# A change to a kernel

A Trainium2 kernel in raw Bass. Each change is traced through the code before it is run; then its result is given, and at the end why.

## The inputs

From the reference program:

~~~python
kernel_name = 'mk_prb_d1_jaxref_r4_b30741'
_drawn_inputs = setup_inputs
def setup_inputs(seed: int=0):
    np.random.seed(seed)
    _w = jnp.asarray
    def _L0_attn_setup():
        import jax, jax.numpy as jnp
        import numpy as np
        import math
        D_MODEL = 256
        NUM_HEADS = 16
        def alibi_slopes(num_heads):
            x = (2 ** 8) ** (1.0 / num_heads)
            return jnp.array([1.0 / x ** (i + 1) for i in range(num_heads)], dtype=jnp.float32)
        key = jax.random.key(seed)
        k1, k2 = jax.random.split(key)
        x = jax.random.normal(k1, (4, 512, D_MODEL), dtype=jnp.float32)
        W_kqv = jax.random.normal(k2, (3 * D_MODEL, D_MODEL), dtype=jnp.float32) * (1.0 / math.sqrt(D_MODEL))
        return {'x': x, 'W_kqv': W_kqv}
    _L0_attn_in = _L0_attn_setup()
    def _L0_ffn_setup():
        import jax, jax.numpy as jnp
        import numpy as np
        B, S, D = (1, 512, 256)
        E, K, F = (8, 2, 352)
        NS = 2
        SCALE = 2.5
        def _swiglu_mlp(x, wg, wu, wd):
            return jax.nn.silu(x @ wg) * (x @ wu) @ wd
        key = jax.random.key(seed)
        ks = jax.random.split(key, 8)
        s = 0.02
        return {'hidden_states': jax.random.normal(ks[0], (B, S, D), jnp.float32), 'gate_w': jax.random.normal(ks[1], (E, D), jnp.float32) * s, 'w_gate': jax.random.normal(ks[2], (E, D, F), jnp.float32) * s, 'w_up': jax.random.normal(ks[3], (E, D, F), jnp.float32) * s, 'w_down': jax.random.normal(ks[4], (E, F, D), jnp.float32) * s, 'sw_gate': jax.random.normal(ks[5], (D, F * NS), jnp.float32) * s, 'sw_up': jax.random.normal(ks[6], (D, F * NS), jnp.float32) * s, 'sw_down': jax.random.normal(ks[7], (F * NS, D), jnp.float32) * s}
    _L0_ffn_in = _L0_ffn_setup()
    _d = {'L0_attn_x': _L0_attn_in['x'], 'L0_attn_W_kqv': _L0_attn_in['W_kqv'], 'L0_ffn_gate_w': _L0_ffn_in['gate_w'], 'L0_ffn_w_gate': _L0_ffn_in['w_gate'], 'L0_ffn_w_up': _L0_ffn_in['w_up'], 'L0_ffn_w_down': _L0_ffn_in['w_down'], 'L0_ffn_sw_gate': _L0_ffn_in['sw_gate'], 'L0_ffn_sw_up': _L0_ffn_in['sw_up'], 'L0_ffn_sw_down': _L0_ffn_in['sw_down']}
    _x0 = _d['L0_attn_x']
    _d['L0_attn_x'] = jax.random.normal(jax.random.fold_in(jax.random.key(seed), 1), (8, 1024, 256), dtype=_x0.dtype)
    del _x0
    return _d
def setup_inputs(seed=0):
    import zlib
    import numpy as np
    out = dict(_drawn_inputs(seed))
    spreads = {}
    factors = {}
    for name, (base, spread) in spreads.items():
        noise = np.random.default_rng([zlib.crc32(name.encode()), seed]).standard_normal(out[name].shape)
        drawn = base * np.exp(spread * noise) if base else spread * noise
        out[name] = jnp.asarray(drawn.astype(out[name].dtype))
    for name, factor in factors.items():
        out[name] = (out[name] * factor).astype(out[name].dtype)
    return out
~~~

## The kernel

This version passes the check below. Parts that the changes do not touch are left out, as marked.

~~~python
from contextlib import ExitStack
import numpy as np
import concourse.bass as bass
from concourse import mybir
F32 = mybir.dt.float32
F32R = mybir.dt.float32r
I32 = mybir.dt.int32
ALU = mybir.AluOpType
ACT = mybir.ActivationFunctionType
AX = mybir.AxisListType
ds = bass.ds
P = 128
B, S, D = 8, 1024, 256
T = B * S
H, HD = 16, 16
E, F = 8, 352
NS = 2
EA = E + NS
KD = D // P
FC = [128, 128, 96]
NBLK = T // P
TT = 512
TB = TT // P
NT = T // TT
MOE_TILES = 2 * T // P + E
EPS = 1e-5
ROUTE_SCALE = 2.5
GU = 2 * F
DN = len(FC) * D
GROUPS = B * H // 4
GH = 4
HQ = S // 2
NK = S // P
QR = 4 * HD
S1_ROWS = QR + 2
S2_ROWS = QR + 3
def hold(eng, sem, value, passed):
    eng.wait_ge(sem, value).then_inc(passed, 1)
class Chain:
    def __init__(self, eng, sem, base=0, passed=None):
        self.eng, self.sem, self.base, self.passed, self.k = eng, sem, base, passed, 0
    def link(self, ins):
        ins.then_inc(self.sem, 1)
        self.k += 1
        if self.passed is None:
            self.eng.wait_ge(self.sem, self.base + self.k)
        else:
            hold(self.eng, self.sem, self.base + self.k, self.passed)
def steps(eng, n, unroll, emit, apart=1, lead=1):
    turns = (n - lead - apart) // unroll
    for j in range(lead):
        emit(j, j % unroll, j // unroll, j == 0, False)
    with eng.Fori(0, turns) as i:
        for u in range(lead, lead + unroll):
            emit(i * unroll + u, u % unroll, i + u // unroll, False, False)
    for j in range(lead + turns * unroll, n):
        emit(j, j % unroll, j // unroll, False, j == n - 1)
def build(nc, x, wqkv, gate_wt, w_gate, w_up, w_down, sw_gate, sw_up, sw_down, ident_in, tri_in, ali, out):
    with ExitStack() as kernel_ctx:
        def dram(name, shape, dt=F32):
            return nc.dram_tensor(name, shape, dt, kind="Internal").ap()
# ... lines 62 to 71 left out
        def sb(name, shape, dt=F32):
            return kernel_ctx.enter_context(nc.sbuf_tensor(name, shape, dt))
        keep = dict(
            ctx=kernel_ctx,
            ident=sb("ident", [P, P]),
            logits=sb("logits", [P, NBLK * E]),
            pick=sb("pick", [P, 2, NBLK]),
            slot=sb("slot", [P, 2, NBLK]),
            count=sb("count", [P, E]),
            em8=sb("em8", [P, E]),
        )
        with ExitStack() as early_ctx:
            def sb(name, shape, dt=F32):
                return early_ctx.enter_context(nc.sbuf_tensor(name, shape, dt))
            keep.update(
                gu32=sb("gu32", [P, KD, GU]), dn32=sb("dn32", [P, DN]),
                shared_gu=[sb(f"shared_gu_{h}", [P, KD * NS * GU], F32R) for h in ("hi", "lo")],
                shared_dn=[sb(f"shared_dn_{h}", [P, NS * DN], F32R) for h in ("hi", "lo")],
                slot_i=sb("slot_i", [P, 2, NBLK], I32),
                token=sb("token", [P, NBLK], I32),
            )
            project(nc, keep, scratch, x, wqkv, gate_wt, sw_gate, sw_up, sw_down, ident_in, tri_in, ali)
            experts(nc, keep, scratch, x, w_gate, w_up, w_down)
        attend(nc, keep, scratch, out)
def split_expert(pool, g, keep, gu, dn, n_all, e, done, count):
    gu32, dn32 = keep["gu32"], keep["dn32"]
    wg = [w[:].rearrange("p (k e f) -> p k e f", k=KD, e=n_all)[:, :, e] for w in gu]
    dv = [([w[0:r, e * DN + c0:e * DN + c1] for w in dn], dn32[0:r, c0:c1])
          for r, c0, c1 in ((P, 0, 2 * D), (FC[2], 2 * D, 3 * D))]
    g.tensor_copy(wg[0], gu32[:]).then_inc(done, 1)
    for (hi, lo), src in dv:
        g.tensor_copy(hi, src).then_inc(done, 1)
    pool.wait_ge(done, count + 3)
    g.tensor_tensor(wg[1], gu32[:], wg[0].bitcast(F32), ALU.subtract).then_inc(done, 1)
    for (hi, lo), src in dv:
        g.tensor_tensor(lo, src, hi.bitcast(F32), ALU.subtract).then_inc(done, 1)
    pool.wait_ge(done, count + 6)
def load_expert(eng, keep, g, u, d, landed):
    gu32, dn32 = keep["gu32"], keep["dn32"]
    eng.dma_start(gu32[:, :, 0:F], g.rearrange("(k p) f -> p k f", p=P)).then_inc(landed, 16)
    eng.dma_start(gu32[:, :, F:2 * F], u.rearrange("(k p) f -> p k f", p=P)).then_inc(landed, 16)
    eng.dma_start(dn32[:, 0:2 * D].rearrange("p (c d) -> p c d", c=2),
                  d[0:2 * P].rearrange("(c p) d -> p c d", p=P)).then_inc(landed, 16)
    eng.dma_start(dn32[0:FC[2], 2 * D:3 * D], d[2 * P:F]).then_inc(landed, 16)
def stage(nc, ctx, keep):
    def sb(name, shape, dt=F32):
        return ctx.enter_context(nc.sbuf_tensor(name, shape, dt))
    def ps(name, shape, dt=F32):
        return ctx.enter_context(nc.psum_tensor(name, shape, dt))
    def sem(name):
        return keep["ctx"].enter_context(nc.semaphore(name))
    return sb, ps, sem
def project(nc, keep, scratch, x, wqkv, gate_wt, sw_gate, sw_up, sw_down, ident_in, tri_in, ali):
    with ExitStack() as ctx:
        sb, ps, sem = stage(nc, ctx, keep)
        ident, logits, pick, slot, count, em8 = (keep[k] for k in ("ident", "logits", "pick", "slot", "count", "em8"))
        w32 = sb("w32", [P, KD, 3 * D])
        w_hi, w_lo = sb("w_hi", [P, KD, 3 * D], F32R), sb("w_lo", [P, KD, 3 * D], F32R)
        g32 = sb("g32", [P, KD, E])
        g_hi, g_lo = sb("g_hi", [P, KD, E], F32R), sb("g_lo", [P, KD, E], F32R)
        tri, ones = sb("tri", [P, P]), sb("ones", [P, P])
        x_sb = [sb(f"x{i}", [P, TB, D]) for i in range(2)]
        xn = [sb(f"xn{i}", [P, TB, D]) for i in range(2)]
# ... lines 135 to 137 left out
        v_out = [sb(f"v_out{i}", [P, TB, D]) for i in range(2)]
# ... lines 139 to 141 left out
        top, chosen = sb("top", [P, NBLK]), sb("chosen", [P, 2, NBLK, E])
        both, carry, run = (sb(n, [P, E, NBLK]) for n in ("both", "carry", "run"))
        region = sb("region", [P, E])
        zeros = cmp_a[:].rearrange("p n e -> p (n e)").bitcast(I32)
        p_xt = ps("p_xt", [P, KD, TT])
        p_qk = [ps(f"p_qk{i}", [P, TT]) for i in range(2)]
        p_v = ps("p_v", [P, TB, D])
        p_g = ps("p_g", [P, TT])
        names = ("w_in ali_st const_in iota_done x_in0 x_in1 ve_ready pow_ready xn_ready xt_ps xt_hi_ok xt_lo_ok "
                 "qk_ps qk_hi_ok qk_lo_ok v_ps v_ok g_ps g_read m_ready cnt_ps "
                 "passed xn_st0 xn_st1 qk_st0 qk_st1 v_st0 v_st1 zero_st dve_ln dve_sel dve_pro pool_pro "
                 "sw_in split")
        s = {n: sem("a_" + n) for n in names.split()}
        block = ctx.enter_context(nc.Block())
        @block.sync
        def _(sp):
            sp.dma_start(w32[:], wqkv.rearrange("(k p) n -> p k n", p=P)).then_inc(s["w_in"], 16)
            sp.dma_start(g32[:], gate_wt.rearrange("(k p) e -> p k e", p=P)).then_inc(s["w_in"], 16)
            sp.dma_start(ident[:], ident_in).then_inc(s["const_in"], 16)
            sp.dma_start(tri[:], tri_in).then_inc(s["const_in"], 16)
            sp.dma_start(scratch["ali"], ali).then_inc(s["ali_st"], 16)
            for i in range(2):
                sp.sem_inc(s[f"qk_st{i}"], 16)
                sp.sem_inc(s[f"v_st{i}"], 16)
            vr = scratch["v"].rearrange("(n b p) d -> n p b d", p=P, b=TB)
            def load_shared(i):
                cols = slice(i * F, (i + 1) * F)
                load_expert(sp, keep, sw_gate[:, cols], sw_up[:, cols], sw_down[cols], s["sw_in"])
            def tile(n, u, turn, first, last):
                pick_n = (lambda a, m: a[m]) if isinstance(n, int) else (
                    lambda a, m: a[ds(m, 1)].rearrange("o p b d -> p (o b) d"))
                if first:
                    load_shared(0)
                sp.wait_ge(s["qk_lo_ok"], 4 * n + 4)
                for hl in range(2):
                    sp.dma_start(scratch["qk"][hl].rearrange("(c p) t -> p c t", p=P)[:, :, ds(n * TT, TT)],
                                 qk_out[u][:, hl].bitcast(F32)).then_inc(s[f"qk_st{u}"], 16)
                sp.wait_ge(s["v_ok"], n + 1)
                sp.dma_start(pick_n(vr, n), v_out[u][:]).then_inc(s[f"v_st{u}"], 16)
            steps(sp, NT, 2, tile, apart=2)
            sp.wait_ge(s["split"], 6)
            load_shared(1)
            for i in range(2):
                sp.wait_ge(s[f"xn_st{i}"], 16 * (NT // 2))
                sp.wait_ge(s[f"qk_st{i}"], 32 * (NT // 2) + 16)
                sp.wait_ge(s[f"v_st{i}"], 16 * (NT // 2 + 1))
            sp.wait_ge(s["ali_st"], 16)
            sp.wait_ge(s["zero_st"], 16)
        @block.gpsimd
        def _(pool):
# ... lines 192 to 195 left out
            def load(n, u):
                pool.dma_start(x_sb[u][:], at(xr, n)).then_inc(s[f"x_in{u}"], 16)
            def store(n, u):
                hold(pool, s["xn_ready"], n + 1, s["passed"])
                pool.dma_start(at(xnr, n), xn[u][:]).then_inc(s[f"xn_st{u}"], 16)
# ... lines 201 to 216 left out
            for n in range(2):
                power(n)
                store(n, n)
                load(n + 2, n)
            def tile(n, u, turn, first, last):
                if not (isinstance(n, int) and n + 2 >= NT):
                    power(n + 2)
                    store(n + 2, u)
                    if not (isinstance(n, int) and n + 4 >= NT):
                        load(n + 4, u)
            steps(pool, NT, 2, tile, apart=4)
            for i in range(NS):
                pool.wait_ge(s["sw_in"], 64 * (i + 1))
                split_expert(pool, g, keep, keep["shared_gu"], keep["shared_dn"], NS, i, s["split"], 6 * i)
        @block.vector
        def _(dve):
            v = nc.vector
            pro = Chain(dve, s["dve_pro"])
            dve.wait_ge(s["w_in"], 32)
            pro.link(v.tensor_copy(w_hi[:], w32[:]))
            pro.link(v.tensor_copy(g_hi[:], g32[:]))
            pro.link(v.tensor_tensor(w_lo[:], w32[:], w_hi[:].bitcast(F32), ALU.subtract))
            pro.link(v.tensor_tensor(g_lo[:], g32[:], g_hi[:].bitcast(F32), ALU.subtract))
            pro.link(v.memset(carry[:], 1.0))
            pro.link(v.memset(carry[:, :, 0:1], 0.0))
            dve.wait_ge(s["iota_done"], 5)
            LN_LINKS = 6
            def moments(n, u, turn):
                c = Chain(dve, s["dve_ln"], n * LN_LINKS, s["passed"])
                dve.wait_ge(s[f"x_in{u}"], 16 * (turn + 1))
                for b in range(TB):
                    last = v.bn_stats(stats[:, b], x_sb[u][:, b])
                c.link(last)
                for b in range(TB):
                    last = v.bn_aggr(mv[:, b], stats[:, b])
                c.link(last)
                v.tensor_scalar(ve[:], mv[:, :, 1], EPS, None, ALU.add).then_inc(s["ve_ready"], 1)
                return c
            def normalise(c, n, u, turn):
                dve.wait_ge(s["pow_ready"], n + 1)
                c.link(v.tensor_tensor(newt[:], root[:], root[:], ALU.mult))
                c.link(v.tensor_tensor(newt[:], newt[:], ve[:], ALU.mult))
                c.link(v.tensor_scalar(newt[:], newt[:], -0.5, 1.5, ALU.mult, ALU.add))
                c.link(v.tensor_tensor(newt[:], newt[:], root[:], ALU.mult))
                if not (isinstance(n, int) and n < 2):
                    dve.wait_ge(s[f"xn_st{u}"], 16 * turn)
                for b in range(TB):
                    last = v.tensor_scalar(xn[u][:, b], x_sb[u][:, b], mv[:, b, 0:1], newt[:, b:b + 1],
                                           ALU.subtract, ALU.mult)
                last.then_inc(s["xn_ready"], 1)
                assert c.k == LN_LINKS
            for n in range(2):
                normalise(moments(n, n, 0), n, n, 0)
            def split_x(n, u):
                dve.wait_ge(s["xt_hi_ok"], n + 1)
                v.tensor_tensor(xt_lo[u][:], p_xt[:], xt_hi[u][:].bitcast(F32), ALU.subtract).then_inc(s["xt_lo_ok"], 1)
            split_x(0, 0)
            def tile(n, u, turn, first, last):
                ahead = not (isinstance(n, int) and n + 2 >= NT)
                if ahead:
                    c = moments(n + 2, u, turn + 1)
                for chunk in range(4):
                    if chunk == 2:
                        if not last:
                            split_x(n + 1, 1 - u)
                        if ahead:
                            normalise(c, n + 2, u, turn + 1)
                    dve.wait_ge(s["qk_hi_ok"], 4 * n + (chunk + 1))
                    v.scalar_tensor_tensor(qk_out[u][:, 1, chunk], p_qk[chunk % 2][:], 1.0 if chunk < 2 else 1 / 16,
                                           qk_out[u][:, 0, chunk].bitcast(F32), ALU.mult,
                                           ALU.subtract).then_inc(s["qk_lo_ok"], 1)
                    if chunk == 1:
                        dve.wait_ge(s["g_ps"], n + 1)
                        v.tensor_copy(logits[:, ds(n * TB * E, TB * E)], p_g[:, 0:TB * E]).then_inc(s["g_read"], 1)
            steps(dve, NT, 2, tile, apart=2)
            c = Chain(dve, s["dve_sel"])
            dve.wait_ge(s["g_read"], NT)
            dve.wait_ge(s["zero_st"], 16)
            lg = logits[:].rearrange("p (n e) -> p n e", e=E)
            em = em8[:, None, :].to_broadcast([P, NBLK, E])
            wide = lambda a: a[:, :, None].to_broadcast([P, NBLK, E])
            def pick_top(src, k):
                c.link(v.tensor_reduce(top[:], src, AX.X, ALU.max))
                c.link(v.tensor_tensor(cmp_a[:], src, wide(top), ALU.is_equal))
# ... lines 301 to 322 left out
        def _(act):
            a = nc.scalar
            def split_x(n, u):
                act.wait_ge(s["xt_ps"], n + 1)
                a.copy(xt_hi[u][:], p_xt[:]).then_inc(s["xt_hi_ok"], 1)
            split_x(0, 0)
            def tile(n, u, turn, first, last):
                act.wait_ge(s[f"qk_st{u}"], 32 * turn + 16)
                for c in range(4):
                    if c == 2 and not last:
                        split_x(n + 1, 1 - u)
                    act.wait_ge(s["qk_ps"], 4 * n + (c + 1))
                    a.mul(qk_out[u][:, 0, c], p_qk[c % 2][:], 1.0 if c < 2 else 1 / 16).then_inc(s["qk_hi_ok"], 1)
                act.wait_ge(s[f"v_st{u}"], 16 * (turn + 1))
                act.wait_ge(s["v_ps"], n + 1)
                a.copy(v_out[u][:], p_v[:]).then_inc(s["v_ok"], 1)
            steps(act, NT, 2, tile)
        @block.tensor
        def _(pe):
            t = nc.tensor
            pe.wait_ge(s["const_in"], 32)
            pe.wait_ge(s["iota_done"], 5)
            pe.wait_ge(s["dve_pro"], 4)
            def turn_x(n, u):
                pe.wait_ge(s["xn_ready"], n + 1)
                for b in range(TB):
                    for k in range(KD):
                        last = t.transpose(p_xt[:, k, b * P:(b + 1) * P], xn[u][:, b, k * P:(k + 1) * P], ident[:])
                last.then_inc(s["xt_ps"], 1)
            turn_x(0, 0)
            def products(dst, lhs, rhs):
                n = 0
                for k in range(KD):
                    for a, b in ((0, 0), (0, 1), (1, 0)):
                        last = t.matmul(dst, lhs[a](k), rhs[b](k), start=(n == 0), stop=(n == 3 * KD - 1))
                        n += 1
                return last
            def tile(n, u, turn, first, last):
                pe.wait_ge(s["xt_lo_ok"], n + 1)
                xs = lambda b: [lambda k, w=w: w[u][:, k, b * P:(b + 1) * P] for w in (xt_hi, xt_lo)]
                if not first:
                    pe.wait_ge(s["g_read"], n)
                for b in range(TB):
                    ins = products(p_g[:, b * E:(b + 1) * E], xs(b), [lambda k, w=w: w[:, k] for w in (g_hi, g_lo)])
                ins.then_inc(s["g_ps"], 1)
                for c in range(4):
                    if c == 2 and not last:
                        turn_x(n + 1, 1 - u)
                    if not (first and c < 2):
                        pe.wait_ge(s["qk_lo_ok"], 4 * n + c - 1)
                    products(p_qk[c % 2][:], [lambda k, w=w: w[:, k, c * P:(c + 1) * P] for w in (w_hi, w_lo)],
                             [lambda k, w=w: w[u][:, k] for w in (xt_hi, xt_lo)]).then_inc(s["qk_ps"], 1)
                if not first:
                    pe.wait_ge(s["v_ok"], n)
                for b in range(TB):
                    ins = products(p_v[:, b], xs(b), [lambda k, w=w: w[:, k, 2 * D:3 * D] for w in (w_hi, w_lo)])
                ins.then_inc(s["v_ps"], 1)
            steps(pe, NT, 2, tile)
            pe.wait_ge(s["m_ready"], 1)
            chosen_by = both[:].rearrange("p e n -> p (e n)")
            t.matmul(p_qk[0][:], tri[:], chosen_by, start=True, stop=True)
            t.matmul(p_qk[1][:], ones[:], chosen_by, start=True, stop=True).then_inc(s["cnt_ps"], 1)
def experts(nc, keep, scratch, x, w_gate, w_up, w_down):
    with ExitStack() as ctx:
        sb, ps, sem = stage(nc, ctx, keep)
        ident, count = keep["ident"], keep["count"]
        wgu = [sb(f"wgu_{h}", [P, KD * E * GU], F32R) for h in ("hi", "lo")]
        wdn = [sb(f"wdn_{h}", [P, E * DN], F32R) for h in ("hi", "lo")]
        slot_c, token_c = sb("slot_c", [P, 2, TB], I32), sb("token_c", [P, TB], I32)
        XB = 4
        x_sb = [sb(f"xe{i}", [P, D]) for i in range(XB)]
        ids = [sb(f"ids{i}", [P, 1], I32) for i in range(XB)]
        xt = [[sb(f"xet_{h}{i}", [P, KD, P], F32R) for i in range(2)] for h in ("hi", "lo")]
        gated, h_sb = sb("gated", [P, F]), sb("h_sb", [P, F])
        ht = [[sb(f"ht_{h}{i}", [P, 3, P], F32R) for i in range(2)] for h in ("hi", "lo")]
        y_sb = [sb(f"y{i}", [P, D]) for i in range(XB)]
        tile_no, t_exp = gated[0:1, 0:MOE_TILES], gated[0:1, MOE_TILES:2 * MOE_TILES]
        t_cmp, t_blk = h_sb[0:1, P:P + MOE_TILES], sb("t_blk", [1, MOE_TILES])
        w_off_i, blk_i = sb("w_off_i", [1, 2, MOE_TILES], I32), sb("blk_i", [1, MOE_TILES], I32)
        nt_i, nt_f = sb("nt_i", [P, E], I32), sb("nt_f", [P, E])
        base, end, one8 = sb("base", [P, E]), sb("end", [P, E]), sb("one8", [P, E])
        adj = sb("adj", [P, E])
        yslot = h_sb[:, 0:2 * NBLK].rearrange("p (k n) -> p k n", k=2)
        keep_slot, pick = keep["slot"], keep["pick"]
        p_x = ps("pe_x", [P, KD, P])
        p_gate, p_up = ps("p_gate", [P, 512]), ps("p_up", [P, 512])
# ... lines 409 to 416 left out
        sh, rt = stream("sh", "r_in0 r_in1 r_in2 r_in3"), stream("rt", "id_in0 id_in1 id_in2 id_in3")
        def io(eng, q, n, src, dst, ids_of=None, residual=None):
            def load(j, u, free):
                if free is not None:
                    eng.wait_ge(q["xt_ps"], free)
                if ids_of is None:
                    eng.dma_start(x_sb[u][:], src[ds(j * P, P)]).then_inc(q[f"x_in{u}"], 16)
                else:
                    blk = eng.value_load(ids_of[0:1, ds(j, 1)], min_val=0, max_val=E * T // P - 1)
                    eng.dma_start(ids[u][:], src[ds(blk * P, P)]).then_inc(q[f"id_in{u}"], 16)
# ... lines 427 to 436 left out
            def step(j, u, turn, first, last):
                if isinstance(j, int) and j > 4:
                    if j + XB - 1 < n:
                        load(j + XB - 1, (u + XB - 1) % XB, j)
                else:
                    load(j + XB - 1, (u + XB - 1) % XB, None if first else j)
                if not first:
                    store(j - 1, (u - 1) % XB)
                if residual is not None and not (isinstance(j, int) and j + 2 >= n):
                    load_residual(j + 2, (u + 2) % XB, turn + (u + 2) // XB)
            def store(j, u):
                eng.wait_ge(q["y_free"], j + 2)
                eng.dma_start(dst[ds(j * P, P)], y_sb[u][:]).then_inc(q[f"y_st{u}"], 16)
            steps(eng, n, XB, step, apart=XB - 1)
            store(n - 1, (n - 1) % XB)
            for i in range(XB):
                eng.wait_ge(q[f"y_st{i}"], 16 * (n // XB + 1))
        @block.gpsimd
        def _(pool):
            g = nc.gpsimd
            g.memset(one8[:], 1.0).then_inc(s["pool_pro"], 1)
            g.iota(tile_no, [[1, MOE_TILES]], base=0, channel_multiplier=0,
                   allow_small_or_imprecise_dtypes=True).then_inc(s["pool_pro"], 1)
            with pool.Fori(0, NT) as n:
                g.tensor_copy(slot_c[:], keep["slot_i"][:, :, ds(n * TB, TB)]).then_inc(s["copied"], 1)
                g.tensor_copy(token_c[:], keep["token"][:, ds(n * TB, TB)]).then_inc(s["copied"], 1)
                hold(pool, s["copied"], 2 * n + 2, s["passed"])
                for c in range(2):
                    for b in range(TB):
                        g.indirect_dma_start(
                            scratch["lists"], bass.IndirectOffsetOnAxis(slot_c[:, c, b:b + 1], 0),
                            token_c[:, b:b + 1], None).then_inc(s["scat"], 16)
                hold(pool, s["scat"], n * (16 * 2 * TB) + 16 * 2 * TB, s["passed"])
            for e in range(E):
                load_expert(pool, keep, w_gate[e], w_up[e], w_down[e], s["w_in"])
                pool.wait_ge(s["w_in"], 64 * (e + 1))
                split_expert(pool, g, keep, wgu, wdn, E, e, s["split"], 6 * e)
            def step(j, u, turn, first, last):
                hold(pool, rt[f"id_in{u}"], 16 * (turn + 1), s["passed"])
                g.indirect_dma_start(x_sb[u][:], None, scratch["xn"],
                                     bass.IndirectOffsetOnAxis(ids[u][:], 0)).then_inc(rt[f"x_in{u}"], 16)
            steps(pool, MOE_TILES, XB, step)
        def pe_stream(pe, q, n, subs, gu, dn, gu_off, dn_off):
            t = nc.tensor
            n_exp = NS if subs == NS else E
            def turn_x(j, u, turn):
                pe.wait_ge(q[f"x_in{u}"], 16 * (turn + 1))
                for k in range(KD):
                    last = t.transpose(p_x[:, k], x_sb[u][:, k * P:(k + 1) * P], ident[:])
                last.then_inc(q["xt_ps"], 1)
# ... lines 487 to 495 left out
            def turn_h(job):
                pe.wait_ge(q["h_ok"], job + 1)
                for c, rows in enumerate(FC):
                    ins = t.transpose(p_h[0:rows, c], h_sb[:, c * P:c * P + rows], ident[:])
                ins.then_inc(q["ht_ps"], 1)
# ... lines 501 to 512 left out
            def step(j, u, turn, first, last):
                if first:
                    turn_x(0, 0, 0)
                for sub in range(subs):
                    job = subs * j + sub
                    off = gu_off(pe, j, sub)
                    if not (isinstance(job, int) and job < 2):
                        jd = j - (2 // subs)
                        down(jd, sub, job_parity(subs, u % 2, sub), dn_off(pe, jd, sub))
                    if not (first and sub == 0):
                        turn_h(job - 1)
                    if sub == 0:
                        pe.wait_ge(q["xt_lo"], j + 1)
# ... lines 526 to 536 left out
        def job_parity(subs, par, sub):
            return par if subs == 1 else sub
        def act_stream(act, q, n, subs):
            a = nc.scalar
            def split_x(j, par):
                act.wait_ge(q["xt_ps"], j + 1)
                a.copy(xt[0][par][:], p_x[:]).then_inc(q["xt_hi"], 1)
# ... lines 544 to 560 left out
            def split_x(j, par):
                dve.wait_ge(q["xt_hi"], j + 1)
                v.tensor_tensor(xt[1][par][:], p_x[:], xt[0][par][:].bitcast(F32), ALU.subtract).then_inc(q["xt_lo"], 1)
# ... lines 564 to 594 left out
        def _(sp):
            io(sp, sh, NBLK, scratch["xn"], scratch["base"], None, x)
            sp.wait_ge(s["tiles_ready"], 1)
            sp.wait_ge(s["scat"], 16 * 2 * NBLK)
            io(sp, rt, MOE_TILES, scratch["lists"], scratch["yr"], blk_i)
        @block.vector
        def _(dve):
            v = nc.vector
            c = Chain(dve, s["tab"])
            dve.wait_ge(s["pool_pro"], 2)
            c.link(v.tensor_scalar(nt_f[:], count[:], float(P - 1), None, ALU.add))
            c.link(v.tensor_copy(nt_i[:], nt_f[:]))
            c.link(v.tensor_scalar(nt_i[:], nt_i[:], 7, None, ALU.arith_shift_right))
            c.link(v.tensor_copy(nt_f[:], nt_i[:]))
            c.link(v.tensor_tensor_scan(end[:], one8[:], nt_f[:], 0.0, ALU.mult, ALU.add))
            c.link(v.tensor_tensor(base[:], end[:], nt_f[:], ALU.subtract))
            c.link(v.tensor_scalar(t_exp, tile_no, end[0:1, 0:1], None, ALU.is_ge))
            for e in range(1, E - 1):
                c.link(v.scalar_tensor_tensor(t_exp, tile_no, end[0:1, e:e + 1], t_exp, ALU.is_ge, ALU.add))
            c.link(v.tensor_copy(t_blk[:], tile_no))
            for e in range(E):
                c.link(v.tensor_scalar(adj[:, e:e + 1], base[:, e:e + 1], -1.0, float(e * T // P), ALU.mult, ALU.add))
                c.link(v.tensor_scalar(t_cmp, t_exp, float(e), adj[0:1, e:e + 1], ALU.is_equal, ALU.mult))
                c.link(v.tensor_tensor(t_blk[:], t_blk[:], t_cmp, ALU.add))
            c.link(v.tensor_scalar(blk_i[:], t_blk[:], float(E * T // P - 1), None, ALU.min))
            c.link(v.tensor_scalar(w_off_i[:, 0], t_exp, float(GU), None, ALU.mult))
            c.link(v.tensor_scalar(w_off_i[:, 1], t_exp, float(DN), None, ALU.mult))
            c.link(v.tensor_copy(yslot, keep_slot[:]))
            for e in range(E):
                c.link(v.tensor_scalar(base[:, e:e + 1], adj[:, e:e + 1], float(-P), None, ALU.mult))
                for k in range(2):
                    c.link(v.tensor_scalar(keep_slot[:, k], pick[:, k], float(e - E), base[:, e:e + 1],
                                           ALU.is_equal, ALU.mult))
                    c.link(v.tensor_tensor(yslot[:, k], yslot[:, k], keep_slot[:, k], ALU.add))
            v.tensor_copy(keep_slot[:], yslot).then_inc(s["tiles_ready"], 1)
            dve_stream(dve, sh, NBLK, NS)
            dve_stream(dve, rt, MOE_TILES, 1)
        @block.scalar
        def _(act):
            act_stream(act, sh, NBLK, NS)
            act_stream(act, rt, MOE_TILES, 1)
        @block.tensor
        def _(pe):
            pe_stream(pe, sh, NBLK, NS, keep["shared_gu"], keep["shared_dn"],
                      lambda pe, j, sub: sub * GU, lambda pe, j, sub: sub * DN)
            pe.wait_ge(s["split"], 6 * E)
            pe.wait_ge(s["tiles_ready"], 1)
            def offset(row, most):
                return lambda pe, j, sub: pe.value_load(w_off_i[0:1, row, ds(j, 1)], min_val=0, max_val=most)
            pe_stream(pe, rt, MOE_TILES, 1, wgu, wdn, offset(0, (E - 1) * GU), offset(1, (E - 1) * DN))
def attend(nc, keep, scratch, out):
    with ExitStack() as ctx:
        sb, ps, sem = stage(nc, ctx, keep)
        ident, logits, pick, slot, em8 = (keep[k] for k in ("ident", "logits", "pick", "slot", "em8"))
        NB_OP = 3
# ... lines 650 to 679 left out
        UNITS = 2 * NK * GH
        HALF = UNITS // 2
        MAX_UNITS = 2 * GH * 4
        CHUNK = 4
        CHUNKS = MAX_UNITS // CHUNK
        AHEAD = [MAX_UNITS * (n + 1) // UNITS for n in range(UNITS)]
        TURN_AT = {2 * CHUNK * c + 14: c for c in range(CHUNKS - 1)}
        OWN_TURN = 6
        OUT_COPY, OUT_TURN = 2, 14
        V_SPREAD = 20
# ... lines 690 to 695 left out
        def ring2(g):
            return g * R2 + (CHUNKS - 1)
# ... lines 698 to 760 left out
        def _(pool):
# ... lines 762 to 772 left out
            CPB = 7
# ... lines 774 to 793 left out
            GB = H // GH
# ... lines 795 to 957 left out
            def products(g, u, half, kb, read):
                pe.wait_ge(s["s2_read"], read)
                if kb == 0:
                    pe.wait_ge(s["v_ok"], g + 1)
                    pe.wait_ge(s["o_ok"], g * 2 + (half + 1))
                for h in range(GH):
                    ins = t.matmul(p_o[32 * h:32 * h + 32], v_op[u][:, kb, h], probs[kb % 4][:, h],
                                   start=(kb == 0), stop=(kb == NK - 1))
                ins.then_inc(s["pv_done"], 1)
# ... lines 967 to 1020 left out
def kernel(L0_attn_x, L0_attn_W_kqv, L0_ffn_gate_w, L0_ffn_w_gate, L0_ffn_w_up, L0_ffn_w_down,
# ... lines 1022 to 1046 left out
    args = [nc.dram_tensor(f"in_{k}", a.shape, mybir.dt.from_np(a.dtype), kind="ExternalInput").ap()
            for k, a in arrays.items()]
    out = nc.dram_tensor("out_0", (T, D), F32, kind="ExternalOutput").ap()
# ... lines 1050 to 1053 left out
~~~

## The check

Each version is built for the chip and then run in the instruction-level simulator with its race detector on. The run must end, and the outputs must be finite and agree with the reference within bounds. A version can fail by a data race, a semaphore race, a deadlock, NaN or inf, wrong values, a read of memory that it has not written, or a refusal by the build. The simulator fills memory that was never written with NaN and refuses most reads of bytes that still belong to an earlier tile.

## Change 1, to the kernel above

~~~diff
--- before.py
+++ after.py
@@ -84,7 +84,7 @@
             def sb(name, shape, dt=F32):
                 return early_ctx.enter_context(nc.sbuf_tensor(name, shape, dt))
             keep.update(
-                gu32=sb("gu32", [P, KD, GU]), dn32=sb("dn32", [P, DN]),
+                staging=(sb("gu32", [P, KD, GU]), sb("dn32", [P, DN])),
                 shared_gu=[sb(f"shared_gu_{h}", [P, KD * NS * GU], F32R) for h in ("hi", "lo")],
                 shared_dn=[sb(f"shared_dn_{h}", [P, NS * DN], F32R) for h in ("hi", "lo")],
                 slot_i=sb("slot_i", [P, 2, NBLK], I32),
@@ -93,21 +93,13 @@
             project(nc, keep, scratch, x, wqkv, gate_wt, sw_gate, sw_up, sw_down, ident_in, tri_in, ali)
             experts(nc, keep, scratch, x, w_gate, w_up, w_down)
         attend(nc, keep, scratch, out)
-def split_expert(pool, g, keep, gu, dn, n_all, e, done, count):
-    gu32, dn32 = keep["gu32"], keep["dn32"]
+def expert_parts(staging, gu, dn, n_all, e):
+    gu32, dn32 = staging
     wg = [w[:].rearrange("p (k e f) -> p k e f", k=KD, e=n_all)[:, :, e] for w in gu]
-    dv = [([w[0:r, e * DN + c0:e * DN + c1] for w in dn], dn32[0:r, c0:c1])
-          for r, c0, c1 in ((P, 0, 2 * D), (FC[2], 2 * D, 3 * D))]
-    g.tensor_copy(wg[0], gu32[:]).then_inc(done, 1)
-    for (hi, lo), src in dv:
-        g.tensor_copy(hi, src).then_inc(done, 1)
-    pool.wait_ge(done, count + 3)
-    g.tensor_tensor(wg[1], gu32[:], wg[0].bitcast(F32), ALU.subtract).then_inc(done, 1)
-    for (hi, lo), src in dv:
-        g.tensor_tensor(lo, src, hi.bitcast(F32), ALU.subtract).then_inc(done, 1)
-    pool.wait_ge(done, count + 6)
-def load_expert(eng, keep, g, u, d, landed):
-    gu32, dn32 = keep["gu32"], keep["dn32"]
+    return [(gu32[:], *wg)] + [(dn32[0:r, c0:c1], *(w[0:r, e * DN + c0:e * DN + c1] for w in dn))
+                               for r, c0, c1 in ((P, 0, 2 * D), (FC[2], 2 * D, 3 * D))]
+def load_expert(eng, staging, g, u, d, landed):
+    gu32, dn32 = staging
     eng.dma_start(gu32[:, :, 0:F], g.rearrange("(k p) f -> p k f", p=P)).then_inc(landed, 16)
     eng.dma_start(gu32[:, :, F:2 * F], u.rearrange("(k p) f -> p k f", p=P)).then_inc(landed, 16)
     eng.dma_start(dn32[:, 0:2 * D].rearrange("p (c d) -> p c d", c=2),
@@ -125,10 +117,7 @@
     with ExitStack() as ctx:
         sb, ps, sem = stage(nc, ctx, keep)
         ident, logits, pick, slot, count, em8 = (keep[k] for k in ("ident", "logits", "pick", "slot", "count", "em8"))
-        w32 = sb("w32", [P, KD, 3 * D])
-        w_hi, w_lo = sb("w_hi", [P, KD, 3 * D], F32R), sb("w_lo", [P, KD, 3 * D], F32R)
-        g32 = sb("g32", [P, KD, E])
-        g_hi, g_lo = sb("g_hi", [P, KD, E], F32R), sb("g_lo", [P, KD, E], F32R)
+        w32, w_hi, w_lo = (sb(n, [P, KD, 3 * D + E], t) for n, t in (("w32", F32), ("w_hi", F32R), ("w_lo", F32R)))
         tri, ones = sb("tri", [P, P]), sb("ones", [P, P])
         x_sb = [sb(f"x{i}", [P, TB, D]) for i in range(2)]
         xn = [sb(f"xn{i}", [P, TB, D]) for i in range(2)]
@@ -142,21 +131,22 @@
         top, chosen = sb("top", [P, NBLK]), sb("chosen", [P, 2, NBLK, E])
         both, carry, run = (sb(n, [P, E, NBLK]) for n in ("both", "carry", "run"))
         region = sb("region", [P, E])
+        staging = [keep["staging"], (sb("gu32b", [P, KD, GU]), sb("dn32b", [P, DN]))]
+        parts = [expert_parts(staging[i], keep["shared_gu"], keep["shared_dn"], NS, i) for i in range(NS)]
         zeros = cmp_a[:].rearrange("p n e -> p (n e)").bitcast(I32)
         p_xt = ps("p_xt", [P, KD, TT])
         p_qk = [ps(f"p_qk{i}", [P, TT]) for i in range(2)]
-        p_v = ps("p_v", [P, TB, D])
-        p_g = ps("p_g", [P, TT])
+        p_v = ps("p_v", [P, TB, 512])
         names = ("w_in ali_st const_in iota_done x_in0 x_in1 ve_ready pow_ready xn_ready xt_ps xt_hi_ok xt_lo_ok "
-                 "qk_ps qk_hi_ok qk_lo_ok v_ps v_ok g_ps g_read m_ready cnt_ps "
+                 "qk_ps qk_hi_ok qk_lo_ok v_ps v_ok g_read m_ready cnt_ps "
                  "passed xn_st0 xn_st1 qk_st0 qk_st1 v_st0 v_st1 zero_st dve_ln dve_sel dve_pro pool_pro "
-                 "sw_in split")
+                 "sw_in split_hi split")
         s = {n: sem("a_" + n) for n in names.split()}
         block = ctx.enter_context(nc.Block())
         @block.sync
         def _(sp):
-            sp.dma_start(w32[:], wqkv.rearrange("(k p) n -> p k n", p=P)).then_inc(s["w_in"], 16)
-            sp.dma_start(g32[:], gate_wt.rearrange("(k p) e -> p k e", p=P)).then_inc(s["w_in"], 16)
+            sp.dma_start(w32[:, :, 0:3 * D], wqkv.rearrange("(k p) n -> p k n", p=P)).then_inc(s["w_in"], 16)
+            sp.dma_start(w32[:, :, 3 * D:], gate_wt.rearrange("(k p) e -> p k e", p=P)).then_inc(s["w_in"], 16)
             sp.dma_start(ident[:], ident_in).then_inc(s["const_in"], 16)
             sp.dma_start(tri[:], tri_in).then_inc(s["const_in"], 16)
             sp.dma_start(scratch["ali"], ali).then_inc(s["ali_st"], 16)
@@ -164,14 +154,13 @@
                 sp.sem_inc(s[f"qk_st{i}"], 16)
                 sp.sem_inc(s[f"v_st{i}"], 16)
             vr = scratch["v"].rearrange("(n b p) d -> n p b d", p=P, b=TB)
-            def load_shared(i):
-                cols = slice(i * F, (i + 1) * F)
-                load_expert(sp, keep, sw_gate[:, cols], sw_up[:, cols], sw_down[cols], s["sw_in"])
             def tile(n, u, turn, first, last):
                 pick_n = (lambda a, m: a[m]) if isinstance(n, int) else (
                     lambda a, m: a[ds(m, 1)].rearrange("o p b d -> p (o b) d"))
                 if first:
-                    load_shared(0)
+                    for i in range(NS):
+                        cols = slice(i * F, (i + 1) * F)
+                        load_expert(sp, staging[i], sw_gate[:, cols], sw_up[:, cols], sw_down[cols], s["sw_in"])
                 sp.wait_ge(s["qk_lo_ok"], 4 * n + 4)
                 for hl in range(2):
                     sp.dma_start(scratch["qk"][hl].rearrange("(c p) t -> p c t", p=P)[:, :, ds(n * TT, TT)],
@@ -179,8 +168,6 @@
                 sp.wait_ge(s["v_ok"], n + 1)
                 sp.dma_start(pick_n(vr, n), v_out[u][:]).then_inc(s[f"v_st{u}"], 16)
             steps(sp, NT, 2, tile, apart=2)
-            sp.wait_ge(s["split"], 6)
-            load_shared(1)
             for i in range(2):
                 sp.wait_ge(s[f"xn_st{i}"], 16 * (NT // 2))
                 sp.wait_ge(s[f"qk_st{i}"], 32 * (NT // 2) + 16)
@@ -225,21 +212,15 @@
                     if not (isinstance(n, int) and n + 4 >= NT):
                         load(n + 4, u)
             steps(pool, NT, 2, tile, apart=4)
+            pool.wait_ge(s["split_hi"], 3 * NS)
             for i in range(NS):
-                pool.wait_ge(s["sw_in"], 64 * (i + 1))
-                split_expert(pool, g, keep, keep["shared_gu"], keep["shared_dn"], NS, i, s["split"], 6 * i)
+                for src, hi, lo in parts[i]:
+                    g.tensor_tensor(lo, src, hi.bitcast(F32), ALU.subtract).then_inc(s["split"], 1)
+            pool.wait_ge(s["split"], 3 * NS)
         @block.vector
         def _(dve):
             v = nc.vector
             pro = Chain(dve, s["dve_pro"])
-            dve.wait_ge(s["w_in"], 32)
-            pro.link(v.tensor_copy(w_hi[:], w32[:]))
-            pro.link(v.tensor_copy(g_hi[:], g32[:]))
-            pro.link(v.tensor_tensor(w_lo[:], w32[:], w_hi[:].bitcast(F32), ALU.subtract))
-            pro.link(v.tensor_tensor(g_lo[:], g32[:], g_hi[:].bitcast(F32), ALU.subtract))
-            pro.link(v.memset(carry[:], 1.0))
-            pro.link(v.memset(carry[:, :, 0:1], 0.0))
-            dve.wait_ge(s["iota_done"], 5)
             LN_LINKS = 6
             def moments(n, u, turn):
                 c = Chain(dve, s["dve_ln"], n * LN_LINKS, s["passed"])
@@ -265,12 +246,19 @@
                                            ALU.subtract, ALU.mult)
                 last.then_inc(s["xn_ready"], 1)
                 assert c.k == LN_LINKS
-            for n in range(2):
-                normalise(moments(n, n, 0), n, n, 0)
+            normalise(moments(0, 0, 0), 0, 0, 0)
+            dve.wait_ge(s["w_in"], 32)
+            pro.link(v.tensor_copy(w_hi[:], w32[:]))
+            pro.link(v.tensor_tensor(w_lo[:], w32[:], w_hi[:].bitcast(F32), ALU.subtract))
             def split_x(n, u):
                 dve.wait_ge(s["xt_hi_ok"], n + 1)
                 v.tensor_tensor(xt_lo[u][:], p_xt[:], xt_hi[u][:].bitcast(F32), ALU.subtract).then_inc(s["xt_lo_ok"], 1)
             split_x(0, 0)
+            normalise(moments(1, 1, 0), 1, 1, 0)
+            def router(n):
+                dve.wait_ge(s["v_ps"], n + 1)
+                v.tensor_copy(logits[:, ds(n * TB * E, TB * E)].rearrange("p (b e) -> p b e", b=TB),
+                              p_v[:, :, D:D + E]).then_inc(s["g_read"], 1)
             def tile(n, u, turn, first, last):
                 ahead = not (isinstance(n, int) and n + 2 >= NT)
                 if ahead:
@@ -285,11 +273,14 @@
                     v.scalar_tensor_tensor(qk_out[u][:, 1, chunk], p_qk[chunk % 2][:], 1.0 if chunk < 2 else 1 / 16,
                                            qk_out[u][:, 0, chunk].bitcast(F32), ALU.mult,
                                            ALU.subtract).then_inc(s["qk_lo_ok"], 1)
-                    if chunk == 1:
-                        dve.wait_ge(s["g_ps"], n + 1)
-                        v.tensor_copy(logits[:, ds(n * TB * E, TB * E)], p_g[:, 0:TB * E]).then_inc(s["g_read"], 1)
+                    if chunk == 1 and not first:
+                        router(n - 1)
             steps(dve, NT, 2, tile, apart=2)
+            router(NT - 1)
             c = Chain(dve, s["dve_sel"])
+            dve.wait_ge(s["iota_done"], 5)
+            c.link(v.memset(carry[:], 1.0))
+            c.link(v.memset(carry[:, :, 0:1], 0.0))
             dve.wait_ge(s["g_read"], NT)
             dve.wait_ge(s["zero_st"], 16)
             lg = logits[:].rearrange("p (n e) -> p n e", e=E)
@@ -335,14 +326,16 @@
                     a.mul(qk_out[u][:, 0, c], p_qk[c % 2][:], 1.0 if c < 2 else 1 / 16).then_inc(s["qk_hi_ok"], 1)
                 act.wait_ge(s[f"v_st{u}"], 16 * (turn + 1))
                 act.wait_ge(s["v_ps"], n + 1)
-                a.copy(v_out[u][:], p_v[:]).then_inc(s["v_ok"], 1)
-            steps(act, NT, 2, tile)
+                a.copy(v_out[u][:], p_v[:, :, 0:D]).then_inc(s["v_ok"], 1)
+                if isinstance(n, int) and n >= NT - NS - 1 and not last:
+                    act.wait_ge(s["sw_in"], 64 * NS)
+                    for src, hi, lo in parts[n - (NT - NS - 1)]:
+                        a.copy(hi, src).then_inc(s["split_hi"], 1)
+            steps(act, NT, 2, tile, apart=NS + 1)
         @block.tensor
         def _(pe):
             t = nc.tensor
             pe.wait_ge(s["const_in"], 32)
-            pe.wait_ge(s["iota_done"], 5)
-            pe.wait_ge(s["dve_pro"], 4)
             def turn_x(n, u):
                 pe.wait_ge(s["xn_ready"], n + 1)
                 for b in range(TB):
@@ -350,6 +343,7 @@
                         last = t.transpose(p_xt[:, k, b * P:(b + 1) * P], xn[u][:, b, k * P:(k + 1) * P], ident[:])
                 last.then_inc(s["xt_ps"], 1)
             turn_x(0, 0)
+            pe.wait_ge(s["dve_pro"], 2)
             def products(dst, lhs, rhs):
                 n = 0
                 for k in range(KD):
@@ -360,11 +354,6 @@
             def tile(n, u, turn, first, last):
                 pe.wait_ge(s["xt_lo_ok"], n + 1)
                 xs = lambda b: [lambda k, w=w: w[u][:, k, b * P:(b + 1) * P] for w in (xt_hi, xt_lo)]
-                if not first:
-                    pe.wait_ge(s["g_read"], n)
-                for b in range(TB):
-                    ins = products(p_g[:, b * E:(b + 1) * E], xs(b), [lambda k, w=w: w[:, k] for w in (g_hi, g_lo)])
-                ins.then_inc(s["g_ps"], 1)
                 for c in range(4):
                     if c == 2 and not last:
                         turn_x(n + 1, 1 - u)
@@ -374,18 +363,20 @@
                              [lambda k, w=w: w[u][:, k] for w in (xt_hi, xt_lo)]).then_inc(s["qk_ps"], 1)
                 if not first:
                     pe.wait_ge(s["v_ok"], n)
+                    pe.wait_ge(s["g_read"], n)
                 for b in range(TB):
-                    ins = products(p_v[:, b], xs(b), [lambda k, w=w: w[:, k, 2 * D:3 * D] for w in (w_hi, w_lo)])
+                    ins = products(p_v[:, b, 0:D + E], xs(b), [lambda k, w=w: w[:, k, 2 * D:] for w in (w_hi, w_lo)])
                 ins.then_inc(s["v_ps"], 1)
             steps(pe, NT, 2, tile)
             pe.wait_ge(s["m_ready"], 1)
+            pe.wait_ge(s["iota_done"], 5)
             chosen_by = both[:].rearrange("p e n -> p (e n)")
             t.matmul(p_qk[0][:], tri[:], chosen_by, start=True, stop=True)
             t.matmul(p_qk[1][:], ones[:], chosen_by, start=True, stop=True).then_inc(s["cnt_ps"], 1)
 def experts(nc, keep, scratch, x, w_gate, w_up, w_down):
     with ExitStack() as ctx:
         sb, ps, sem = stage(nc, ctx, keep)
-        ident, count = keep["ident"], keep["count"]
+        ident, count, em8 = keep["ident"], keep["count"], keep["em8"]
         wgu = [sb(f"wgu_{h}", [P, KD * E * GU], F32R) for h in ("hi", "lo")]
         wdn = [sb(f"wdn_{h}", [P, E * DN], F32R) for h in ("hi", "lo")]
         slot_c, token_c = sb("slot_c", [P, 2, TB], I32), sb("token_c", [P, TB], I32)
@@ -396,13 +387,14 @@
         gated, h_sb = sb("gated", [P, F]), sb("h_sb", [P, F])
         ht = [[sb(f"ht_{h}{i}", [P, 3, P], F32R) for i in range(2)] for h in ("hi", "lo")]
         y_sb = [sb(f"y{i}", [P, D]) for i in range(XB)]
-        tile_no, t_exp = gated[0:1, 0:MOE_TILES], gated[0:1, MOE_TILES:2 * MOE_TILES]
-        t_cmp, t_blk = h_sb[0:1, P:P + MOE_TILES], sb("t_blk", [1, MOE_TILES])
+        tile_no = sb("tile_no", [1, MOE_TILES])
+        stg = keep["staging"][1]
+        t_exp, t_cmp, t_blk = (stg[0:1, i * MOE_TILES:(i + 1) * MOE_TILES] for i in range(3))
         w_off_i, blk_i = sb("w_off_i", [1, 2, MOE_TILES], I32), sb("blk_i", [1, MOE_TILES], I32)
         nt_i, nt_f = sb("nt_i", [P, E], I32), sb("nt_f", [P, E])
         base, end, one8 = sb("base", [P, E]), sb("end", [P, E]), sb("one8", [P, E])
-        adj = sb("adj", [P, E])
-        yslot = h_sb[:, 0:2 * NBLK].rearrange("p (k n) -> p k n", k=2)
+        adj, back = sb("adj", [P, E]), sb("back", [P, E])
+        yslot = stg[:, 3 * MOE_TILES:3 * MOE_TILES + 2 * NBLK].rearrange("p (k n) -> p k n", k=2)
         keep_slot, pick = keep["slot"], keep["pick"]
         p_x = ps("pe_x", [P, KD, P])
         p_gate, p_up = ps("p_gate", [P, 512]), ps("p_up", [P, 512])
@@ -451,11 +443,32 @@
             store(n - 1, (n - 1) % XB)
             for i in range(XB):
                 eng.wait_ge(q[f"y_st{i}"], 16 * (n // XB + 1))
+        TILE_LINKS = 9
+        def tables(c):
+            g = nc.gpsimd
+            c.link(g.tensor_scalar(t_exp, tile_no[:], end[0:1, 0:1], None, ALU.is_ge))
+            for e in range(1, E - 1):
+                c.link(g.tensor_scalar(t_cmp, tile_no[:], end[0:1, e:e + 1], None, ALU.is_ge))
+                c.link(g.tensor_tensor(t_exp, t_exp, t_cmp, ALU.add))
+            c.link(g.tensor_copy(t_blk, tile_no[:]))
+            for e in range(E):
+                c.link(g.tensor_scalar(t_cmp, t_exp, float(e), adj[0:1, e:e + 1], ALU.is_equal, ALU.mult))
+                c.link(g.tensor_tensor(t_blk, t_blk, t_cmp, ALU.add))
+            c.link(g.tensor_scalar(blk_i[:], t_blk, float(E * T // P - 1), None, ALU.min))
+            c.link(g.tensor_scalar(w_off_i[:, 0], t_exp, float(GU), None, ALU.mult))
+            c.link(g.tensor_scalar(w_off_i[:, 1], t_exp, float(DN), None, ALU.mult))
+            c.link(g.tensor_copy(yslot, keep_slot[:]))
+            for e in range(E):
+                for k in range(2):
+                    c.link(g.tensor_scalar(keep_slot[:, k], pick[:, k], float(e - E), back[:, e:e + 1],
+                                           ALU.is_equal, ALU.mult))
+                    c.link(g.tensor_tensor(yslot[:, k], yslot[:, k], keep_slot[:, k], ALU.add))
+            g.tensor_copy(keep_slot[:], yslot).then_inc(s["tiles_ready"], 1)
         @block.gpsimd
         def _(pool):
             g = nc.gpsimd
             g.memset(one8[:], 1.0).then_inc(s["pool_pro"], 1)
-            g.iota(tile_no, [[1, MOE_TILES]], base=0, channel_multiplier=0,
+            g.iota(tile_no[:], [[1, MOE_TILES]], base=0, channel_multiplier=0,
                    allow_small_or_imprecise_dtypes=True).then_inc(s["pool_pro"], 1)
             with pool.Fori(0, NT) as n:
                 g.tensor_copy(slot_c[:], keep["slot_i"][:, :, ds(n * TB, TB)]).then_inc(s["copied"], 1)
@@ -468,9 +481,16 @@
                             token_c[:, b:b + 1], None).then_inc(s["scat"], 16)
                 hold(pool, s["scat"], n * (16 * 2 * TB) + 16 * 2 * TB, s["passed"])
             for e in range(E):
-                load_expert(pool, keep, w_gate[e], w_up[e], w_down[e], s["w_in"])
+                load_expert(pool, keep["staging"], w_gate[e], w_up[e], w_down[e], s["w_in"])
                 pool.wait_ge(s["w_in"], 64 * (e + 1))
-                split_expert(pool, g, keep, wgu, wdn, E, e, s["split"], 6 * e)
+                parts = expert_parts(keep["staging"], wgu, wdn, E, e)
+                for src, hi, lo in parts:
+                    g.tensor_copy(hi, src).then_inc(s["split"], 1)
+                pool.wait_ge(s["split"], 6 * e + 3)
+                for src, hi, lo in parts:
+                    g.tensor_tensor(lo, src, hi.bitcast(F32), ALU.subtract).then_inc(s["split"], 1)
+                pool.wait_ge(s["split"], 6 * e + 6)
+            tables(Chain(pool, s["tab"], TILE_LINKS, s["passed"]))
             def step(j, u, turn, first, last):
                 hold(pool, rt[f"id_in{u}"], 16 * (turn + 1), s["passed"])
                 g.indirect_dma_start(x_sb[u][:], None, scratch["xn"],
@@ -515,10 +535,10 @@
                     turn_x(0, 0, 0)
                 for sub in range(subs):
                     job = subs * j + sub
-                    off = gu_off(pe, j, sub)
                     if not (isinstance(job, int) and job < 2):
                         jd = j - (2 // subs)
                         down(jd, sub, job_parity(subs, u % 2, sub), dn_off(pe, jd, sub))
+                    off = gu_off(pe, j, sub)
                     if not (first and sub == 0):
                         turn_h(job - 1)
                     if sub == 0:
@@ -608,25 +628,10 @@
             c.link(v.tensor_copy(nt_f[:], nt_i[:]))
             c.link(v.tensor_tensor_scan(end[:], one8[:], nt_f[:], 0.0, ALU.mult, ALU.add))
             c.link(v.tensor_tensor(base[:], end[:], nt_f[:], ALU.subtract))
-            c.link(v.tensor_scalar(t_exp, tile_no, end[0:1, 0:1], None, ALU.is_ge))
-            for e in range(1, E - 1):
-                c.link(v.scalar_tensor_tensor(t_exp, tile_no, end[0:1, e:e + 1], t_exp, ALU.is_ge, ALU.add))
-            c.link(v.tensor_copy(t_blk[:], tile_no))
-            for e in range(E):
-                c.link(v.tensor_scalar(adj[:, e:e + 1], base[:, e:e + 1], -1.0, float(e * T // P), ALU.mult, ALU.add))
-                c.link(v.tensor_scalar(t_cmp, t_exp, float(e), adj[0:1, e:e + 1], ALU.is_equal, ALU.mult))
-                c.link(v.tensor_tensor(t_blk[:], t_blk[:], t_cmp, ALU.add))
-            c.link(v.tensor_scalar(blk_i[:], t_blk[:], float(E * T // P - 1), None, ALU.min))
-            c.link(v.tensor_scalar(w_off_i[:, 0], t_exp, float(GU), None, ALU.mult))
-            c.link(v.tensor_scalar(w_off_i[:, 1], t_exp, float(DN), None, ALU.mult))
-            c.link(v.tensor_copy(yslot, keep_slot[:]))
-            for e in range(E):
-                c.link(v.tensor_scalar(base[:, e:e + 1], adj[:, e:e + 1], float(-P), None, ALU.mult))
-                for k in range(2):
-                    c.link(v.tensor_scalar(keep_slot[:, k], pick[:, k], float(e - E), base[:, e:e + 1],
-                                           ALU.is_equal, ALU.mult))
-                    c.link(v.tensor_tensor(yslot[:, k], yslot[:, k], keep_slot[:, k], ALU.add))
-            v.tensor_copy(keep_slot[:], yslot).then_inc(s["tiles_ready"], 1)
+            c.link(v.tensor_scalar(adj[:], em8[:], float(T // P), float(T // P * E), ALU.mult, ALU.add))
+            c.link(v.tensor_tensor(adj[:], adj[:], base[:], ALU.subtract))
+            c.link(v.tensor_scalar(back[:], adj[:], float(-P), None, ALU.mult))
+            assert c.k == TILE_LINKS
             dve_stream(dve, sh, NBLK, NS)
             dve_stream(dve, rt, MOE_TILES, 1)
         @block.scalar
~~~

### Trace

1. Hunks in order.
- Setup: `gu32` and `dn32` become `keep["staging"]`. `split_expert` becomes `expert_parts`, and `load_expert` takes `staging`.
- `project` memory: the router weights join `w32`/`w_hi`/`w_lo`, 776 columns wide. A second pair `gu32b`, `dn32b` is added. `p_v` becomes `[P, TB, 512]`, `p_g` and `g_ps` go, and `split_hi` is new.
- `project` SP: both shared experts are loaded at the first tile.
- `project` Pool: only the lo parts remain, after `split_hi`.
- `project` DVE: the prologue is reordered and `iota_done` moves. `router` reads `p_v[:, :, D:D+E]`.
- `project` ACT: hi copies are added at late tiles, with `apart=NS + 1`.
- `project` PE: gate products fold into `p_v`, and its waits move.
- `experts`: `tile_no` gets its own tensor. `t_exp`, `t_cmp`, `t_blk`, `yslot` move into `dn32`, and `back` is new. `tables` moves from DVE to Pool on semaphore `tab`. `off` is read after `down`.

2. PSUM in `project`. `p_xt` is 2*512 fp32 = 2 banks, `p_qk` 2 banks, `p_v` 4*2 KiB = 4 banks; total 8. Each product writes `p_v[:, b, 0:264]` from `w[:, k, 512:776]`, 264 columns inside one bank, and each b has its own bank, so each `start` clears only its own group. Fits.

3. Weight writers. `w32[:, :, 0:768]` and `w32[:, :, 768:]` are both loaded and counted by `w_in` 32. DVE then makes `w_hi` and `w_lo`, two `pro` links, and PE has `pe.wait_ge(s["dve_pro"], 2)` before any product. Closed.

4. Can the prologue deadlock? DVE: `normalise(0)`, weights, `split_x(0, 0)`, which needs `xt_hi_ok` 1. ACT needs `xt_ps` 1, and PE's `turn_x(0, 0)` needs `const_in` 32 and `xn_ready` 1, already given by `normalise(0)`. Then `normalise(1)` gives `xn_ready` 2, which PE needs only at c == 2 of tile 0. No cycle.

5. ACT's hi copies. `turns = (16-1-3)//2 = 6`, so the loop covers tiles 1..12, and 13, 14, 15 are Python integers. `n >= 13 and not last` gives 13 and 14, so `parts[0]` and `parts[1]`. `act.wait_ge(s["sw_in"], 128)` covers all eight loads. Three increments each give `split_hi` 6, matching `pool.wait_ge(s["split_hi"], 3 * NS)`. The staging buffers are distinct, so dropping SP's wait on `split` leaves no overwrite in `project`. Closed.

6. Does PE overwrite `p_v` too early? Tile n waits `v_ok` n and `g_read` n. The n-th `g_read` comes from `router(n - 1)` at DVE's chunk 1 of tile n, which needs `v_ps` n, given by PE's tile n-1, and `qk_hi_ok` 4n+2, given after PE's chunk 1. PE's chunk 2 waits `qk_lo_ok` 4n+1. The ring advances.

7. Do ACT and DVE read `p_v` banks at once? The Trainium skill's PSUM page counts a ScalarE read beside a VectorE read of one bank and quadrant as a collision. Middle trip, n = 7: DVE's `router(6)` follows `dve.wait_ge(s["qk_hi_ok"], 30)`. ACT issues that increment in tile 7, after its `a.copy(v_out[u][:], p_v[:, :, 0:D])` of tile 6 in its in-order queue. Those two are kept apart.

8. Last trip: `router(NT - 1)` stands after `steps`. Its only fresh wait is `dve.wait_ge(s["v_ps"], 16)`. DVE's latest ACT-side fact is `qk_hi_ok` 64, issued before ACT's last v copy. ACT's copy waits `v_ps` 16 as well, plus `v_st`. Both engines are released by the same increment and read the same four banks, disjoint columns, with nothing between them. This is an unordered same-bank pair. Whether the detector counts read against read is not printed, so it is held as a likely bank conflict.

9. Moved `iota_done`. DVE now waits 5 before the two `carry` memsets, and PE before the `tri`/`ones` matmuls. The selection lines are partly left out; the hidden users of `dve_sel` cannot be checked.

10. keep 3,648 and early 44,288 bytes; `wgu` 90,112, `wdn` 49,152; the remaining printed tensors about 23.7 KB; sum about 210,900 of about 212,800. `tile_no` replaces `t_blk` at 544 bytes, so growth is `back`, 32 bytes. The hidden lines prevent an exact total; no refusal is indicated.

11. The scratch views. `stg` is `dn32`, 768 wide: three rows of 136 reach 408, `yslot` ends at 536. Before `tables`, Pool has `pool.wait_ge(s["split"], 48)`, so all reads of `dn32` by the last expert are done. No shared-stream work touches it any longer. Fine.

12. Values. DVE's links are nt_f, nt_i, shift, nt_f, end, base, adj, adj, back = 9, equal to `TILE_LINKS`. `adj` is 64*em8 + 512 - base; the name and use `e - E` suggest em8 = e - 8, giving 64e - base, as before. The comparison written as `tensor_scalar` then `tensor_tensor` gives the same sums. GpSimd touches only SBUF here. Legal.

13. Who orders `end` for Pool? DVE writes it at its fifth link: `c.link(v.tensor_tensor_scan(end[:], ...))`. Pool's first table instruction is `c.link(g.tensor_scalar(t_exp, tile_no[:], end[0:1, 0:1], None, ALU.is_ge))`. `link` issues the instruction first, increments `tab`, and only then waits `9 + 1`. The constructor `Chain(pool, s["tab"], TILE_LINKS, s["passed"])` emits no wait.

14. Could an earlier Pool wait carry DVE's progress? Pool waits on `copied` (its own copies), `scat` (its own DMAs), `w_in` (its own loads) and `split` (its own arithmetic). DVE increments none of these. DVE waits `pool_pro` 2, which orders Pool before DVE, not the reverse. Both programs share one Block. So DVE's write of `end` and Pool's read have no ordering edge. From the second table instruction on, `tab` 10 includes all nine DVE links, so `adj` and `back` are ordered; the first read of `end` is not.

15. The same gap touches `tab` itself: Pool's first increment is unordered with DVE's waits for 1..9, so a DVE wait could be met by Pool's increment. That is a semaphore race too. The unordered read of `end` belongs to the start of that instruction, while the increment comes at its completion, so the memory race is met before it.

16. The remaining change, `off` after `down`, only reorders register loads whose `w_off_i` is covered by PE's wait on `tiles_ready`. Closed.

17. Weighing: the possible `p_v` bank conflict at the last router comes first in time. The missing edge before Pool's read of `end` holds on every schedule, though DVE will usually be long finished. Both are memory accesses without order; the semaphore race accompanies the second. Forecast: failure as a data race, with some chance that the semaphore is named instead.

Verdict before the run: it fails with a data race (chance of passing: 8 in 100).

### Result

The version failed with a data race.

~~~text
PsumBankConflict: PSUM bank conflict (core 0): Activation READ(p_v) and the earlier DVE READ(p_v) both use PSUM bank 4, partitions 0-31, and nothing orders them: the earlier instruction is DVE instruction #370 and engine Activation is only synchronized with DVE instructions through #367.
Prior Instruction I-571 : DVE TensorCopy wait:S[a_v_ps]>=16 out=[dt.float32@logits_set+480:[[512, 128], [1, 32]]] in=[dt.float32@p_v_set+256:[[2048, 128], [512, 4], [1, 8]]]  update:S[a_g_read]++1
Current Instruction I-767 : ACT TensorCopy wait:S[a_v_ps]>=16 out=[dt.float32@v_out1_set:[[1024, 128], [1, 1024]]] in=[dt.float32@p_v_set:[[2048, 128], [512, 4], [1, 256]]]  update:S[a_v_ok]++1
~~~

## Trying a fix

Step 8 found it: DVE's `router(NT - 1)` (#370) and ACT's last `p_v` copy both wait only `a_v_ps` 16, and meet in bank 4. Let DVE wait for `v_ok` NT. Steps 13 to 15 found the missing `tab` edge; Pool must wait for `TILE_LINKS` before `tables`.

~~~diff
--- before.py
+++ after.py
@@ -277,4 +277,5 @@
                         router(n - 1)
             steps(dve, NT, 2, tile, apart=2)
+            dve.wait_ge(s["v_ok"], NT)
             router(NT - 1)
             c = Chain(dve, s["dve_sel"])
@@ -491,4 +492,5 @@
                     g.tensor_tensor(lo, src, hi.bitcast(F32), ALU.subtract).then_inc(s["split"], 1)
                 pool.wait_ge(s["split"], 6 * e + 6)
+            pool.wait_ge(s["tab"], TILE_LINKS)
             tables(Chain(pool, s["tab"], TILE_LINKS, s["passed"]))
             def step(j, u, turn, first, last):
~~~

ACT's sixteenth `v_ok` needs `v_ps`, `v_st1` and `sw_in`, none of which needs the last router, so the first wait cannot deadlock. DVE's nine `tab` links need only `pool_pro`, given earlier; Pool's later increments then follow every increment that DVE's waits count. No memory is added. The risk is in left-out lines: users of `dve_sel`, the SBUF total, or a fault further on in the experts. A pass is more likely than not. Chance of passing: 77 in 100.

The patched version passed the check.

The run confirms that both waits together satisfy the check; neither was run alone, so the `tab` wait is not proven by itself, and the version was not run on a chip. It cures both missing edges. It puts the last router copy after ACT's last copy of the same four banks and keeps the rest of the change. One correction: "both wait only `a_v_ps` 16" omits ACT's `act.wait_ge(s[f"v_st{u}"], 16 * (turn + 1))`, which does not order DVE's read.

## Why change 1 failed

The deciding rule, from the Trainium skill's PSUM page and confirmed by the message, is that two engines may not be in one bank and quadrant at once, reads against reads included. Before the change ACT alone read `p_v`, and DVE took the logits from `p_g`, in another bank.

The second rule concerns `tab`: a semaphore orders only what stands after a wait. `link` issues its instruction before it waits, so the first reader of another engine's result needs a wait ahead of it.

On a chip, overlap raises `PSUM_COLLISION` and mostly gives wrong data; the shared release makes overlap likely (not run).

The trace in hindsight. Step 8 decided it, naming the very pair in the message. Step 17 rightly puts this pair first in time; its "possible" carries on the doubt of step 8, since this pair too has no edge on any schedule. The result settles step 8's doubt whether the detector counts two reads. Steps 13 to 15 named a second fault, which the first run did not reach; the patched version does not have it, since `pool.wait_ge(s["tab"], TILE_LINKS)` now precedes `tables`. Step 12 guessed the values of `em8`, and step 9 left hidden selection lines open; the patched version passed with both as they were. The space sum recounts to 210,912 bytes, in line with step 10.

To carry over. When a change packs a result that a second engine reads into a PSUM bank that another engine already reads, check every pair of accesses by different engines to one bank and quadrant for an ordering edge, reads against reads included. Look also at the drain after the last tile, where an edge supplied by the next tile is gone.
